# Causal multi-head softmax attention with a moving-average term and output projection

A Trainium2 kernel in raw Bass, and a series of changes to it. Each change is traced through the code, then its result is given.

Three stages run in turn: one normalises and projects the input, one computes causal attention, and one adds the moving-average term, projects and adds the residual. The attention stage walks 16 pairs of batch and four-head group. For each pair the tensor engine scores 160 units into three PSUM `slot` banks, the vector engine reduces them into `pmax`, and `turn` moves the negated row maxima, split into three bf16 parts, towards `mrow`, which `rows` copies into `qst`. While the units of pair n are scored, the 40 blocks of pair n-1 pass through `scores`, the exponential on the scalar engine and `product`, with `qst`, `kst` and `val` held in three buffers. Counting semaphores that start at `START` order the tensor, vector, scalar and sync engines, and the sync engine issues every load, row copy and store of this stage.

## The inputs

The reference program's inputs, by name, type and shape:

~~~text
L0_attn_x: float32 [4, 2048, 256]
L0_attn_W_attn: float32 [256, 512]
L0_attn_W_k2: float32 [256, 256]
L0_attn_W_proj: float32 [256, 256]
L0_ffn_W_r: float32 [256, 256]
L0_ffn_W_k: float32 [256, 256]
L0_ffn_W_v: float32 [256, 256]
L0_ffn_mu_r: float32 [256]
L0_ffn_mu_k: float32 [256]
~~~

## The kernel

This version passes the check below. Parts that the changes do not touch are left out, as marked.

~~~python
import concourse.bass as bass
from concourse import mybir
from contextlib import ExitStack
FP32 = mybir.dt.float32
BF16 = mybir.dt.bfloat16
ALU = mybir.AluOpType
ACT = mybir.ActivationFunctionType
AX = mybir.AxisListType
B, T, C = 4, 2048, 256
H = 16
D = C // H
P = 128
CB = C // P
CH = 512
NTILE = B * T // P
TPC = CH // P
CPB = T // CH
TPB = T // P
QH = 4
QPB = H // QH
NQ = B * QPB
PAD = 32
NS = 3
SCALE = 1.0 / float(D) ** 0.5
MA_K, SLOPE, EPS = 0.02, 0.02, 1e-5
MASKED = -1.0e30
Q_PARTS = (0, 1, 2, 0, 1, 0)
K_PARTS = (0, 0, 0, 1, 1, 2)
SR = D * len(Q_PARTS)
MR = SR + NS
START = 16
def at(i, count=1):
    return slice(i, i + count) if isinstance(i, int) else bass.ds(i, count)
class Scratch:
    def __init__(self, nc):
        def dram(name, shape, dt):
            return nc.dram_tensor(name, shape, dt, kind="Internal").ap()
# ... lines 38 to 47 left out
def project_stage(nc, ap, scr):
    with ExitStack() as ctx:
        def sb(name, shape, dt=FP32):
            return ctx.enter_context(nc.sbuf_tensor(name, shape, dt))
        def sem(name):
            return ctx.enter_context(nc.semaphore(name))
# ... lines 54 to 87 left out
        bank = [ctx.enter_context(nc.psum_tensor(f"pbank{i}", [P, CH], FP32)) for i in range(8)]
# ... lines 89 to 97 left out
        def loop_sem(name):
            loop_sems.append(sem(name))
            return loop_sems[-1]
# ... lines 101 to 141 left out
        NC = B * CPB
        x_rows = ap["x"].rearrange("b (n p) c -> p (b n) c", p=P)
        with nc.Block() as block:
            @block.vector
            def _(dve):
                def statistics(b, some):
                    for j in some:
                        i = at(b * TPB + j)
# ... lines 150 to 155 left out
                def deviation(b):
# ... lines 157 to 168 left out
                    dve.wait_ge(chain, START + b * 7 + 5)
                    nc.vector.tensor_tensor(rstd[:, some], t1[:, :], inv[:, :], ALU.mult).then_inc(chain, 1)
                    nc.vector.tensor_copy(mean[:, some], mv[:, :, 0]).then_inc(chain, 1)
                    dve.wait_ge(chain, START + b * 7 + 7)
                def normalise(c, tile0):
# ... lines 174 to 178 left out
                def batch(b, last):
                    for c in range(CPB):
# ... lines 181 to 198 left out
                        for m in range(4):
# ... lines 200 to 205 left out
                            if m < CB:
                                nc.vector.scalar_tensor_tensor(out=qan[:, m, :], in0=bank[2 + m][:, :], scalar=-SCALE,
                                                               in1=qan[:, m, :], op0=ALU.mult,
                                                               op1=ALU.max).then_inc(qan_done, 1)
                            if not last:
                                b1 = b + 1
# ... lines 212 to 255 left out
            def _(pe):
                def transpose_chunk(c, n):
                    pe.wait_ge(xn_done, START + n * TPC + TPC)
                    pe.wait_ge(relu_done, START + n * 2)
                    for k in range(CB):
# ... lines 261 to 264 left out
                def batch(b, last_batch):
                    for c in range(CPB):
# ... lines 267 to 269 left out
                        for m in range(4):
                            pe.wait_ge(gate_done if m < 2 else rv_done, START + n * 2)
                            for k in range(CB):
                                last = nc.tensor.matmul(bank[2 + m][:, :], w_attn[:, k, P * m:P * (m + 1)],
# ... lines 274 to 338 left out
                def deviation(b):
                    act.wait_ge(mv_done, START + b * TPB + TPB)
                    act.wait_ge(chain, START + b * 7)
                    nc.scalar.activation(std[:, :], mv[:, :, 1],
                                         ACT.Sqrt, bias=eps[:, :]).then_inc(std_done, 1)
# ... lines 344 to 410 left out
            @block.gpsimd
            def _(pool):
                nc.gpsimd.memset(zrow[:, :], 0.0).then_inc(zeroed, 1)
                nc.gpsimd.memset(ident[:, :], 0.0).then_inc(consts, 1)
                nc.gpsimd.memset(eps[:, :], EPS).then_inc(consts, 1)
                for i in range(2):
                    nc.gpsimd.memset(vpad[i][:, :, :, :], 0.0).then_inc(consts, 1)
                pool.wait_ge(consts, 4)
                nc.gpsimd.affine_select(out=ident[:, :], in_=ident[:, :], compare_op=ALU.not_equal, fill=1.0,
                                        base=0, pattern=[[-1, P]], channel_multiplier=1).then_inc(consts, 1)
                for i in range(2):
                    nc.gpsimd.memset(vpad[i][:, :, :, D:D + 1], 1.0).then_inc(consts, 1)
                pool.wait_ge(consts, 7)
                with pool.Fori(0, B) as b:
                    for c in range(CPB):
                        n = b * CPB + c
                        pool.wait_ge(xn_done, START + n * TPC + TPC)
                        pool.wait_ge(v_stored[c % 2], START + (b * 2 + c // 2) * 16 * QPB)
                        pool.sem_inc(gate, 1)
                        nc.gpsimd.tensor_copy(vpad[c % 2][:, :, :, 0:D].rearrange("p j h d -> p (j h) d"),
                                              xn[c % 2][:, :, :].rearrange("p j (h d) -> p (j h) d", d=D)
                                              ).then_inc(vpad_done, 1)
                        pool.wait_ge(part_stored, START + n * 16 * 8)
                        for m in range(4):
                            pool.wait_ge(rest_done, START + n * 4 + m + 1)
                            pool.sem_inc(gate, 1)
                            nc.gpsimd.tensor_copy(part[:, m, 1, :], rest[m % 2][:, :]).then_inc(mid_done, 1)
                            pool.wait_ge(mid_done, START + n * 4 + m + 1)
                            nc.gpsimd.tensor_tensor(part[:, m, 2, :], rest[m % 2][:, :], part[:, m, 1, :],
                                                    ALU.subtract).then_inc(low_done, 1)
            @block.sync
            def _(sp):
                def rows(dram, n):
                    return dram[at(n * CH, CH), :].rearrange("(j p) c -> p j c", p=P)
                for c in range(CPB):
                    tiles = slice(TPC * c, TPC * (c + 1))
                    sp.dma_start(x_all[:, tiles, :], x_rows[:, tiles, :]).then_inc(x_loaded[c], 16)
                for s in loop_sems:
                    sp.sem_inc(s, START)
                sp.wait_ge(w_loaded, 16 * 7)
                for b in range(1, B):
                    tiles = slice(TPB * b, TPB * (b + 1))
                    sp.dma_start(x_all[:, tiles, :], x_rows[:, tiles, :]).then_inc(x_rest_loaded, 16)
                sp.wait_ge(zeroed, 1)
                sp.dma_start(scr.xn[B * T:B * T + 1, :], zrow[:, :]).then_inc(tail_stored, 16)
                with sp.Fori(0, B) as b:
                    for c in range(CPB):
                        n = b * CPB + c
                        ts = slice(CH * c, CH * (c + 1))
                        sp.wait_ge(xn_done, START + n * TPC + TPC)
                        sp.dma_start(rows(scr.xn, n), xn[c % 2][:, :, :]).then_inc(xn_stored[c % 2], 16)
                        sp.wait_ge(vpad_done, START + n + 1)
                        for qd in range(QPB):
                            sp.dma_start(scr.v[at(b * QPB + qd), ts, :].rearrange("a (j p) w -> p (a j) w", p=P),
                                         vpad[c % 2][:, :, QH * qd:QH * (qd + 1), :].rearrange("p j h w -> p j (h w)")
                                         ).then_inc(v_stored[c % 2], 16)
                        sp.wait_ge(qan_done, START + n * 2 + 2)
                        sp.dma_start(scr.qa[at(b), :, :, ts].rearrange("a k p t -> p (a k) t"),
                                     qan[:, :, :]).then_inc(qan_stored, 16)
                        for m in range(4):
                            sp.wait_ge(low_done, START + n * 4 + m + 1)
                            dst = scr.q if m < 2 else scr.k
                            for half in range(2):
                                sp.dma_start(
                                    dst[at(b * QPB + 2 * (m % 2) + half), :, :, ts].rearrange("a s r t -> (a r) s t"),
                                    part[64 * half:64 * half + 64, m, :, :]).then_inc(part_stored, 16)
                        sp.wait_ge(ka_done, START + n * 2 + 2)
                        sp.dma_start(rows(scr.ka, n), ka[:, :, :]).then_inc(ka_stored, 16)
                        for i, dst in enumerate((scr.qa_part, scr.ka_part)):
                            sp.wait_ge(alow_done, START + n * 2 + i + 1)
                            for m in range(CB):
                                sp.dma_start(dst[at(b), :, P * m:P * (m + 1), ts].rearrange("a s r t -> (a r) s t"),
                                             apart[:, i, m, :, :]).then_inc(apart_stored, 16)
                        sp.wait_ge(res_done, START + n * 2 + 2)
                        sp.dma_start(rows(scr.res, n), res[:, :, :]).then_inc(res_stored, 16)
                sp.wait_ge(tail_stored, 16)
                for i in range(2):
                    sp.wait_ge(xn_stored[i], START + NC // 2 * 16)
                    sp.wait_ge(v_stored[i], START + NC // 2 * 16 * QPB)
                sp.wait_ge(part_stored, START + NC * 16 * 8)
                sp.wait_ge(qan_stored, START + NC * 16)
                sp.wait_ge(apart_stored, START + NC * 16 * 4)
                sp.wait_ge(ka_stored, START + NC * 16)
                sp.wait_ge(res_stored, START + NC * 16)
def attention_stage(nc, scr):
    NK = T // P
    BUFS = 3
    SLOTS = 3
    PAIRS = 3
    RQ = 6
    VQ = 2
    SEGS = CPB
    units = [(i, h, seg) for i in range(NK) for h in range(QH) for seg in range(i // TPC + 1)]
    NU = len(units) + 1
    blocks = [(c, j) for c in range(CPB) for j in range(TPC * (c + 1))]
    NB = len(blocks)
    assert BUFS * NU % SLOTS == 0 and BUFS * NB % PAIRS == 0 and (NQ - 1) % BUFS == 0
    def cut(c, j):
        return max(0, P * (j - TPC * c))
    def width(u):
        i, _, seg = u
        return min(CH, P * (i + 1) - CH * seg)
    cost = [sum(CH - cut(*blk) for blk in blocks[:n + 1]) for n in range(NB)]
    ucost = [sum(width(u) for u in units[:n + 1]) for n in range(len(units))]
    LEAD = 0.90
    quota = [sum(uc <= ucost[-1] * co / (LEAD * cost[-1]) for uc in ucost) for co in cost]
    quota = [min(q, len(units)) for q in quota]
    full = quota.index(len(units))
    turn_at = min(full + 2, NB - 1)
    with ExitStack() as ctx:
        def sb(name, shape, dt=FP32):
            return ctx.enter_context(nc.sbuf_tensor(name, shape, dt))
        def sem(name):
            return ctx.enter_context(nc.semaphore(name))
        qst = [sb(f"qst{i}", [P, QH, T], BF16) for i in range(BUFS)]
        kst = [sb(f"kst{i}", [P, QH, T], BF16) for i in range(BUFS)]
        val = [sb(f"val{i}", [P, NK, QH * PAD]) for i in range(BUFS)]
        prob = [sb(f"prob{i}", [P, 2, CH]) for i in range(2 * PAIRS)]
        yt = [sb(f"yt{i}", [P, CH]) for i in range(2)]
        pmax = sb("pmax", [P, NK * QH, SEGS])
        nmax = sb("nmax", [P, NK * QH])
        nrest = sb("nrest", [P, NK * QH])
        npart = sb("npart", [P, NS, NK * QH], BF16)
        mrow = sb("mrow", [NK * QH, NS, P], BF16)
        ident = sb("a_ident", [P, P], BF16)
        mask_kq = sb("mask_kq", [P, P], BF16)
        mask_qk = sb("mask_qk", [P, P], BF16)
        score = [ctx.enter_context(nc.psum_tensor(f"score{i}", [P, 2, CH], FP32)) for i in range(2)]
        acc = ctx.enter_context(nc.psum_tensor("acc", [P, CH], FP32))
        slot = [ctx.enter_context(nc.psum_tensor(f"slot{i}", [P, CH], FP32)) for i in range(SLOTS)]
        consts = sem("a_consts")
        ones_done = sem("a_ones")
        loop_sems = []
        def loop_sem(name):
            loop_sems.append(sem(name))
            return loop_sems[-1]
        q_loaded = [loop_sem(f"q_loaded{i}") for i in range(BUFS)]
        v_loaded = [loop_sem(f"v_loaded{i}") for i in range(BUFS)]
        m_loaded = [loop_sem(f"m_loaded{i}") for i in range(BUFS)]
        peak_scored = loop_sem("peak_scored")
        peak_read = loop_sem("peak_read")
        nmax_done = loop_sem("nmax_done")
        scored = loop_sem("scored")
        exp_done = loop_sem("exp_done")
        pv_done = loop_sem("pv_done")
        acc_copied = loop_sem("acc_copied")
        gate = sem("a_gate")
        y_stored = [loop_sem(f"y_stored{i}") for i in range(2)]
        def steps(eng, step):
            step(0, 0, True, False)
            with eng.Fori(0, (NQ - 1) // BUFS) as r:
                for s in range(1, BUFS + 1):
                    step(r, s, True, True)
            step(NQ // BUFS, NQ % BUFS, False, True)
        def filled(r, s):
            return r + s // BUFS + 1
        with nc.Block() as block:
            @block.sync
            def _(sp):
                def load(n, buf):
                    for i, part in enumerate(Q_PARTS):
                        sp.dma_start(qst[buf][D * i:D * (i + 1), :, :],
                                     scr.q[at(n), part, :, :].rearrange("a (h d) t -> d (a h) t", d=D)
                                     ).then_inc(q_loaded[buf], 16)
                    for i, part in enumerate(K_PARTS):
                        sp.dma_start(kst[buf][D * i:D * (i + 1), :, :],
                                     scr.k[at(n), part, :, :].rearrange("a (h d) t -> d (a h) t", d=D)
                                     ).then_inc(q_loaded[buf], 16)
                    for i in range(VQ):
                        some = slice(NK // VQ * i, NK // VQ * (i + 1))
                        sp.dma_start(val[buf][:, some, :],
                                     scr.v[at(n), :, :].rearrange("a (j p) w -> p (a j) w", p=P)[:, some, :]
                                     ).then_inc(v_loaded[buf], 16)
                def store(n, c):
                    sp.wait_ge(acc_copied, START + (n - 1) * CPB + c + 1)
                    sp.dma_start(scr.y[at(n - 1), :, CH * c:CH * (c + 1)].rearrange("a p t -> (a p) t"),
                                 yt[c % 2][:, :]).then_inc(y_stored[c % 2], 16)
                def rows(n, buf):
                    sp.wait_ge(peak_read, START + n * NU + NU)
                    for i in range(NS):
                        sp.dma_start(qst[buf][SR + i:SR + i + 1, :, :].rearrange("a h (i t) -> a (h i) t", t=P),
                                     mrow[:, i, :]).then_inc(m_loaded[buf], 16)
                def step(r, s, more):
                    n = r * BUFS + s
                    sp.wait_ge(pv_done, START + (n - 1) * NB)
                    if more:
                        load(n + 1, (s + 1) % BUFS)
                    for c in range(CPB - 1):
                        store(n, c)
                    rows(n, s % BUFS)
                    store(n, CPB - 1)
                for s in loop_sems:
                    sp.sem_inc(s, START)
                load(0, 0)
                load(1, 1)
                rows(0, 0)
                with sp.Fori(0, (NQ - 1) // BUFS - 1) as r:
                    for s in range(1, BUFS + 1):
                        step(r, s, True)
                for s in range(1, BUFS + 1):
                    step((NQ - 1) // BUFS - 1, s, s < BUFS)
                for c in range(CPB):
                    store(NQ, c)
                for i in range(2):
                    sp.wait_ge(y_stored[i], START + NQ * CPB // 2 * 16)
            @block.tensor
            def _(pe):
                def peak(r, s, w):
                    n = r * BUFS + s
                    buf, dst = s % BUFS, slot[(NU * s + w) % SLOTS]
                    i, h, seg = units[w]
                    wd = width(units[w])
                    diag = seg == i // TPC
                    pe.wait_ge(peak_read, START + n * NU + w - SLOTS + 1)
                    last = nc.tensor.matmul(dst[:, 0:wd], qst[buf][0:SR, h, P * i:P * (i + 1)],
                                            kst[buf][0:SR, h, CH * seg:CH * seg + wd], start=True, stop=not diag)
                    if diag:
                        last = nc.tensor.matmul(dst[:, wd - P:wd], ident[:, :], mask_qk[:, :], start=False, stop=True)
                    last.then_inc(peak_scored, 1)
                def turn(r, s):
                    n = r * BUFS + s
                    dst = slot[(NU * s + NU - 1) % SLOTS][:, :].bitcast(BF16)
                    pe.wait_ge(peak_read, START + n * NU + NU - SLOTS)
                    pe.wait_ge(nmax_done, START + n * 5 + 5)
                    pe.sem_inc(gate, 1)
                    for i in range(NS):
                        last = nc.tensor.transpose(dst[0:NK * QH, P * i:P * (i + 1)], npart[:, i, :], ident[:, :])
                    last.then_inc(peak_scored, 1)
                def scores(r, s, b, half):
                    m = r * BUFS + s - 1
                    c, j = blocks[b]
                    q, k, dst = qst[(s - 1) % BUFS], kst[(s - 1) % BUFS], score[half]
                    t0 = CH * c + cut(c, j)
                    wd = CH - cut(c, j)
                    diag = j >= TPC * c
                    pe.wait_ge(exp_done, START + m * 2 * NB + 2 * b + half - 1)
                    for e in range(2):
                        h = 2 * half + e
                        last = nc.tensor.matmul(dst[:, e, 0:wd], k[0:MR, h, P * j:P * (j + 1)],
                                                q[0:MR, h, t0:t0 + wd], start=True, stop=not diag)
                        if diag:
                            last = nc.tensor.matmul(dst[:, e, 0:P], ident[:, :], mask_kq[:, :],
                                                    start=False, stop=True)
                    last.then_inc(scored, 1)
                def product(r, s, b):
                    m = r * BUFS + s - 1
                    c, j = blocks[b]
                    v = val[(s - 1) % BUFS]
                    wd = CH - cut(c, j)
                    pe.wait_ge(exp_done, START + m * 2 * NB + 2 * b + 2)
                    if j == 0:
                        pe.wait_ge(acc_copied, START + m * CPB + c)
                    for h in range(QH):
                        p = prob[(2 * (NB * (s - 1) + b) + h // 2) % (2 * PAIRS)]
                        last = nc.tensor.matmul(acc[PAD * h:PAD * (h + 1), cut(c, j):CH],
                                                v[:, j, PAD * h:PAD * (h + 1)], p[:, h % 2, 0:wd],
                                                start=(j == 0), stop=(j == TPC * (c + 1) - 1))
                    last.then_inc(pv_done, 1)
                def step(r, s, peaks, main):
                    if peaks:
                        pe.wait_ge(q_loaded[s % BUFS], START + 16 * 2 * RQ * filled(r, s))
                    if not main:
                        pe.wait_ge(consts, 7)
                        for w in range(len(units)):
                            peak(r, s, w)
                        turn(r, s)
                        return
                    pe.wait_ge(ones_done, BUFS)
                    pe.wait_ge(m_loaded[(s - 1) % BUFS], START + 16 * NS * filled(r, s - 1))
                    pe.wait_ge(v_loaded[(s - 1) % BUFS], START + 16 * VQ * filled(r, s - 1))
                    done = 0
                    for b in range(NB):
                        todo = quota[b] - done if peaks else 0
                        gap = [todo // 3 + (todo % 3 > x) for x in range(3)]
                        for x in range(3):
                            if x < 2:
                                scores(r, s, b, x)
                            elif b > 0:
                                product(r, s, b - 1)
                            for _ in range(gap[x]):
                                peak(r, s, done)
                                done += 1
                        if peaks and b == turn_at:
                            turn(r, s)
                    product(r, s, NB - 1)
                steps(pe, step)
            @block.gpsimd
            def _(pool):
                nc.gpsimd.memset(ident[:, :], 0.0).then_inc(consts, 1)
                nc.gpsimd.memset(mask_qk[:, :], 0.0).then_inc(consts, 1)
                nc.gpsimd.memset(mask_kq[:, :], 0.0).then_inc(consts, 1)
                pool.wait_ge(consts, 4)
                nc.gpsimd.affine_select(out=ident[:, :], in_=ident[:, :], compare_op=ALU.not_equal, fill=1.0,
                                        base=0, pattern=[[-1, P]], channel_multiplier=1).then_inc(consts, 1)
                nc.gpsimd.affine_select(out=mask_qk[:, :], in_=mask_qk[:, :], compare_op=ALU.is_ge, fill=MASKED,
                                        base=0, pattern=[[-1, P]], channel_multiplier=1).then_inc(consts, 1)
                nc.gpsimd.affine_select(out=mask_kq[:, :], in_=mask_kq[:, :], compare_op=ALU.is_ge, fill=MASKED,
                                        base=0, pattern=[[1, P]], channel_multiplier=-1).then_inc(consts, 1)
                pool.wait_ge(consts, 7)
                for i in range(BUFS):
                    if i:
                        pool.wait_ge(ones_done, i)
                    nc.gpsimd.memset(kst[i][SR:MR, :, :], 1.0).then_inc(ones_done, 1)
            @block.scalar
            def _(act):
                def step(r, s, peaks, main):
                    if not main:
                        return
                    m = r * BUFS + s - 1
                    for b, (c, j) in enumerate(blocks):
                        wd = CH - cut(c, j)
                        act.wait_ge(pv_done, START + m * NB + b - PAIRS + 1)
                        for half in range(2):
                            p = prob[(2 * (NB * (s - 1) + b) + half) % (2 * PAIRS)]
                            act.wait_ge(scored, START + m * 2 * NB + 2 * b + half + 1)
                            nc.scalar.activation(p[:, :, 0:wd], score[half][:, :, 0:wd], ACT.Exp,
                                                 scale=SCALE).then_inc(exp_done, 1)
                        if c and j == 0:
                            copy_sums(m, c - 1, b)
                    copy_sums(m, CPB - 1, NB)
                def copy_sums(m, c, products):
                    act.wait_ge(pv_done, START + m * NB + products)
                    act.wait_ge(y_stored[c % 2], START + (m * (CPB // 2) + c // 2) * 16)
                    nc.scalar.activation(yt[c % 2][:, :], acc[:, :], ACT.Copy).then_inc(acc_copied, 1)
                steps(act, step)
            @block.vector
            def _(dve):
                def step(r, s, peaks, main):
                    if not peaks:
                        return
                    n = r * BUFS + s
                    for w, u in enumerate(units):
                        i, h, seg = u
                        dve.wait_ge(peak_scored, START + n * NU + w + 1)
                        if w == 0:
                            dve.wait_ge(nmax_done, START + n * 5)
                        nc.vector.tensor_reduce(pmax[:, NK * h + i, seg:seg + 1],
                                                slot[(NU * s + w) % SLOTS][:, 0:width(u)], AX.X,
                                                ALU.max).then_inc(peak_read, 1)
                    dve.wait_ge(peak_read, START + n * NU + NU - 1)
                    nc.vector.tensor_reduce(nmax[:, :], pmax[:, :, :], AX.X, ALU.max, negate=True
                                            ).then_inc(nmax_done, 1)
                    dve.wait_ge(nmax_done, START + n * 5 + 1)
                    nc.vector.tensor_copy(npart[:, 0, :], nmax[:, :]).then_inc(nmax_done, 1)
                    dve.wait_ge(nmax_done, START + n * 5 + 2)
                    nc.vector.tensor_tensor(nrest[:, :], nmax[:, :], npart[:, 0, :], ALU.subtract
                                            ).then_inc(nmax_done, 1)
                    dve.wait_ge(nmax_done, START + n * 5 + 3)
                    nc.vector.tensor_copy(npart[:, 1, :], nrest[:, :]).then_inc(nmax_done, 1)
                    dve.wait_ge(nmax_done, START + n * 5 + 4)
                    nc.vector.tensor_tensor(npart[:, 2, :], nrest[:, :], npart[:, 1, :], ALU.subtract
                                            ).then_inc(nmax_done, 1)
                    dve.wait_ge(peak_scored, START + n * NU + NU)
                    back = (s - 1) % BUFS
                    fills = r + (s - 1) // BUFS + 1
                    dve.wait_ge(m_loaded[back], START + 16 * NS * fills)
                    nc.vector.tensor_copy(mrow[:, :, :].rearrange("p s t -> p (s t)"),
                                          slot[(NU * s + NU - 1) % SLOTS][:, :].bitcast(BF16)[0:NK * QH, 0:NS * P]
                                          ).then_inc(peak_read, 1)
                nc.vector.memset(pmax[:, :, :], -3.0e38).then_inc(consts, 1)
                dve.wait_ge(consts, 7)
                steps(dve, step)
def mix_stage(nc, ap, scr):
    TILES = 2
    NI = TILES * B
    STEPS = TPB // TILES
    OUTS = 4
    GH = P // D
    items = [(2 * half + one, t) for half in range(B // 2) for t in range(TILES) for one in range(2)]
    closes = [t == TILES - 1 for _, t in items]
    FIRST = 1 + 2 * len(Q_PARTS)
    THEN = 4
    with ExitStack() as ctx:
        def sb(name, shape, dt=FP32):
            return ctx.enter_context(nc.sbuf_tensor(name, shape, dt))
        def sem(name):
            return ctx.enter_context(nc.semaphore(name))
        w_proj = sb("w_proj", [P, CB, C])
        ident = sb("m_ident", [P, P])
        strict = sb("strict", [P, P])
        own = sb("own", [P, H])
# ... lines 792 to 809 left out
        abank = [ctx.enter_context(nc.psum_tensor(f"abank{i}", [P, QH, P], FP32)) for i in range(QPB)]
        ybank = ctx.enter_context(nc.psum_tensor("ybank", [P, CH], FP32))
        zbank = ctx.enter_context(nc.psum_tensor("zbank", [P, CH], FP32))
        obank = ctx.enter_context(nc.psum_tensor("obank", [P, QPB, P], FP32))
        kbank = ctx.enter_context(nc.psum_tensor("kbank", [P, CH], FP32))
# ... lines 815 to 818 left out
        def loop_sem(name):
            loop_sems.append(sem(name))
            return loop_sems[-1]
# ... lines 822 to 843 left out
        CONSTS = 5 + 4 + B
        with nc.Block() as block:
            @block.sync
            def _(sp):
                def columns(r):
                    return at(r * (TILES * P), TILES * P)
                def load(r, b):
                    for dst, parts, src in ((kst[b], K_PARTS, scr.ka_part), (qst[b], Q_PARTS, scr.qa_part)):
                        for i, part in enumerate(parts):
                            sp.dma_start(dst[D * i:D * (i + 1), :, :],
                                         src[b, part, :, columns(r)].rearrange("(h d) t -> d h t", d=D)
                                         ).then_inc(loaded[b], 16)
                    sp.dma_start(yraw[b][:, :, :],
                                 scr.y[QPB * b:QPB * (b + 1), :, columns(r)].rearrange("q p t -> p q t")
                                 ).then_inc(loaded[b], 16)
                def load_rest(r, b):
                    row = r * (TILES * P) + b * T
                    def tokens(dram, first):
                        return dram[at(first, TILES * P), :].rearrange("(i p) c -> p i c", p=P)
                    sp.dma_start(vnext[b][:, :, :], tokens(scr.xn, row + 1)).then_inc(rest_loaded[b], 16)
                    sp.dma_start(qa[b][:, :, :], scr.qa[b, :, :, columns(r)].rearrange("k p t -> p k t")
                                 ).then_inc(rest_loaded[b], 16)
                    sp.dma_start(ka[b][:, :, :], tokens(scr.ka, row)).then_inc(rest_loaded[b], 16)
                    sp.dma_start(res[b][:, :, :], tokens(scr.res, row)).then_inc(rest_loaded[b], 16)
                def store(r, k):
                    m = r * NI + k
                    b, t = items[k]
                    row = (r * TILES + t) * P
                    sp.wait_ge(out_done, START + m + 1)
                    sp.dma_start(ap["out"][b, at(row, P), :], outt[k % OUTS][:, :]
                                 ).then_inc(stored[k % OUTS], 16)
                def step(r, first, last):
                    for k in range(NI):
                        m = r * NI + k
                        if closes[k] and not last:
                            sp.wait_ge(a_done, START + m * QPB + QPB)
                            sp.sem_inc(gate, 1)
                            sp.wait_ge(yt_done, START + m + 1)
                            sp.sem_inc(gate, 1)
                            load(r + 1, items[k][0])
                        if not (first and k < 2):
                            r0, k0 = r + (k - 2) // NI, (k - 2) % NI
                            store(r0, k0)
                            if closes[k0] and not (last and k >= 2):
                                load_rest(r0 + 1, items[k0][0])
                for s in loop_sems:
                    sp.sem_inc(s, START)
                for b in range(B):
                    load(0, b)
                    load_rest(0, b)
                    if b == 0:
                        sp.dma_start(w_proj[:, :, :], ap["w_proj"].rearrange("(k p) n -> p k n", p=P)
                                     ).then_inc(w_loaded, 16)
                step(0, True, False)
                with sp.Fori(1, STEPS - 1) as r:
                    step(r, False, False)
                step(STEPS - 1, False, True)
                for k in (NI - 2, NI - 1):
                    store(STEPS - 1, k)
                for i in range(OUTS):
                    sp.wait_ge(stored[i], START + STEPS * NI // OUTS * 16)
            @block.tensor
            def _(pe):
                def span(k):
                    t = items[k][1]
                    return slice(P * t, P * (t + 1))
                def turn(r, k):
                    m = r * NI + k
                    b = items[k][0]
                    pe.wait_ge(loaded[b], START + r * (16 * FIRST) + 16 * FIRST)
                    pe.wait_ge(out_done, START + m - 2)
                    for q in range(QPB):
                        last = nc.tensor.transpose(ybank[:, P * q:P * (q + 1)], yraw[b][:, q, span(k)], ident[:, :])
                    last.then_inc(yt_done, 1)
# ... lines 918 to 971 left out
                def project(r, k, ahead):
# ... lines 973 to 979 left out
                    last.then_inc(p_done, 1)
                def step(r, first, last):
                    for k in range(NI):
                        after = not (last and k == NI - 1)
                        before = not (first and k == 0)
                        r1, k1 = r + (k + 1) // NI, (k + 1) % NI
                        r0, k0 = r + (k - 1) // NI, (k - 1) % NI
                        carried(r, k)
                        apply(r, k)
                        if after:
                            turn(r1, k1)
                        if before:
                            turn_sum(r0, k0)
                        if after:
                            inner(r1, k1)
                        turn_back(r, k)
                        update(r, k)
                        if before:
                            project(r0, k0, 1 + after)
# ... lines 999 to 1008 left out
            @block.gpsimd
            def _(pool):
                nc.gpsimd.memset(ident[:, :], 0.0).then_inc(consts, 1)
                nc.gpsimd.memset(strict[:, :], 1.0).then_inc(consts, 1)
                nc.gpsimd.memset(own[:, :], 1.0).then_inc(consts, 1)
                for i in range(2):
                    nc.gpsimd.memset(e[i][:, :, :], 0.0).then_inc(consts, 1)
                pool.wait_ge(consts, 5)
                nc.gpsimd.affine_select(out=ident[:, :], in_=ident[:, :], compare_op=ALU.not_equal, fill=1.0,
                                        base=0, pattern=[[-1, P]], channel_multiplier=1).then_inc(consts, 1)
                nc.gpsimd.affine_select(out=strict[:, :], in_=strict[:, :], compare_op=ALU.is_gt, fill=0.0,
                                        base=0, pattern=[[1, P]], channel_multiplier=-1).then_inc(consts, 1)
                rows = own[:, :].rearrange("p (g h) -> p g h", g=CB)
                nc.gpsimd.affine_select(out=rows, in_=rows, compare_op=ALU.is_ge, fill=0.0,
                                        base=0, pattern=[[0, CB], [-D, GH]], channel_multiplier=1).then_inc(consts, 1)
                pool.wait_ge(consts, 8)
                nc.gpsimd.affine_select(out=rows, in_=rows, compare_op=ALU.is_ge, fill=0.0,
                                        base=D - 1, pattern=[[0, CB], [D, GH]],
                                        channel_multiplier=-1).then_inc(consts, 1)
                for b in range(B):
                    nc.gpsimd.memset(state[b][:, :], 0.0).then_inc(consts, 1)
                def error(r, k):
                    m = r * NI + k
                    pool.wait_ge(rest_loaded[items[k][0]], START + r * (16 * THEN) + 16 * THEN)
                    pool.wait_ge(y_done, START + m + 1)
                    pool.wait_ge(s_done, START + m - 1)
                    nc.gpsimd.tensor_tensor(e[k % 2][:, :, 0:D], y[k % 2][:, :, :],
                                            vnext[items[k][0]][:, items[k][1], :].rearrange("p (h d) -> p h d", d=D),
                                            ALU.subtract).then_inc(e_done, 1)
                def keep(r, k):
                    m = r * NI + k
                    pool.wait_ge(i_done, START + m + 1)
                    pool.wait_ge(snew_done, START + m + 1)
                    nc.gpsimd.tensor_tensor(state[items[k][0]][:, :], state[items[k][0]][:, :], snew[k % 2][:, :],
                                            ALU.add).then_inc(state_done, 1)
                pool.wait_ge(consts, CONSTS)
                error(0, 0)
                with pool.Fori(0, STEPS - 1) as r:
                    for k in range(NI):
                        error(r + (k + 1) // NI, (k + 1) % NI)
                        keep(r, k)
                for k in range(NI):
                    if k < NI - 1:
                        error(STEPS - 1, k + 1)
                    keep(STEPS - 1, k)
            @block.scalar
            def _(act):
                def back(r, k):
                    m = r * NI + k
                    act.wait_ge(o_done, START + m + 1)
                    act.wait_ge(z_done, START + m - 1)
                    nc.scalar.activation(y2t[k % 2][:, :], obank[:, :, :].rearrange("p q t -> p (q t)"),
                                         ACT.Copy).then_inc(y2t_done, 1)
                def both(r, k):
                    m = r * NI + k
                    act.wait_ge(w_done, START + m + 1)
                    act.wait_ge(p_done, START + m - 1)
                    nc.scalar.activation(ysumt[k % 2][:, :, :].rearrange("p g t -> p (g t)"), zbank[:, 0:C],
                                         ACT.Copy).then_inc(ysumt_done, 1)
                def step(r, first):
                    for k in range(NI):
                        if not (first and k == 0):
                            both(r + (k - 1) // NI, (k - 1) % NI)
                        back(r, k)
                step(0, True)
                with act.Fori(1, STEPS) as r:
                    step(r, False)
                both(STEPS - 1, NI - 1)
            @block.vector
            def _(dve):
# ... lines 1079 to 1120 left out
                def finish(r, k):
                    m = r * NI + k
                    dve.wait_ge(p_done, START + m + 1)
                    dve.wait_ge(stored[k % OUTS], START + (r * (NI // OUTS) + k // OUTS) * 16)
                    nc.vector.tensor_tensor(outt[k % OUTS][:, :], ybank[:, 0:C], res[items[k][0]][:, items[k][1], :],
                                            ALU.add).then_inc(out_done, 1)
                def step(r, first, last):
                    for k in range(NI):
                        r1, k1 = r + (k + 1) // NI, (k + 1) % NI
                        carried(r, k)
                        if not (last and k == NI - 1):
                            attention(r1, k1)
                            masks(r1, k1)
                        own_blocks(r, k)
                        total(r, k)
                        if not (first and k == 0):
                            finish(r + (k - 1) // NI, (k - 1) % NI)
# ... lines 1138 to 1152 left out
_INS = ['L0_attn_x', 'L0_attn_W_attn', 'L0_attn_W_k2', 'L0_attn_W_proj', 'L0_ffn_W_r', 'L0_ffn_W_k',
        'L0_ffn_W_v', 'L0_ffn_mu_r', 'L0_ffn_mu_k']
_OUTS = [((B, T, C), 'float32')]
def kernel(**inputs):
# ... lines 1157 to 1162 left out
    for name in _INS:
        a = _np.ascontiguousarray(inputs[name])
        arrays[f"in_{name}_dram"] = a
        args.append(nc.dram_tensor(f"in_{name}_dram", a.shape, _mybir.dt.from_np(a.dtype), kind="ExternalInput").ap())
    for i, (shape, dtype) in enumerate(_OUTS):
        dt = _mybir.dt.from_np(_np.dtype(dtype))
        args.append(nc.dram_tensor(f"out_{i}_dram", shape, dt, kind="ExternalOutput").ap())
# ... lines 1170 to 1174 left out
~~~

## The check

Each version is built for the chip and then run in the instruction-level simulator with its race detector on. The run must end, and the outputs must be finite and agree with the reference within bounds. A version can fail by a data race (a PSUM bank conflict among them), a semaphore race, a deadlock, NaN or inf, wrong values, a read of memory that it has not written, or a refusal by the build. The simulator fills memory that was never written with NaN and refuses most reads of bytes that still belong to an earlier tile.

## Change 1, to the kernel above

This one passes the check and is taken as given; a later change starts from it.

~~~diff
--- before.py
+++ after.py
@@ -735,6 +735,15 @@
                 steps(act, step)
             @block.vector
             def _(dve):
+                def reduce(r, s, w):
+                    n = r * BUFS + s
+                    i, h, seg = units[w]
+                    dve.wait_ge(peak_scored, START + n * NU + w + 1)
+                    if w == 0:
+                        dve.wait_ge(nmax_done, START + n * 5)
+                    nc.vector.tensor_reduce(pmax[:, NK * h + i, seg:seg + 1],
+                                            slot[(NU * s + w) % SLOTS][:, 0:width(units[w])], AX.X,
+                                            ALU.max).then_inc(peak_read, 1)
                 def step(r, s, peaks, main):
                     if not peaks:
                         return
~~~

## Change 2, on top of change 1

~~~diff
--- before.py
+++ after.py
@@ -504,19 +504,23 @@
     NU = len(units) + 1
     blocks = [(c, j) for c in range(CPB) for j in range(TPC * (c + 1))]
     NB = len(blocks)
+    EARLY = QH * TPC
     assert BUFS * NU % SLOTS == 0 and BUFS * NB % PAIRS == 0 and (NQ - 1) % BUFS == 0
     def cut(c, j):
         return max(0, P * (j - TPC * c))
     def width(u):
         i, _, seg = u
         return min(CH, P * (i + 1) - CH * seg)
-    cost = [sum(CH - cut(*blk) for blk in blocks[:n + 1]) for n in range(NB)]
-    ucost = [sum(width(u) for u in units[:n + 1]) for n in range(len(units))]
-    LEAD = 0.90
-    quota = [sum(uc <= ucost[-1] * co / (LEAD * cost[-1]) for uc in ucost) for co in cost]
-    quota = [min(q, len(units)) for q in quota]
-    full = quota.index(len(units))
-    turn_at = min(full + 2, NB - 1)
+    LAST = NB - TPC - 1
+    OVERHEAD = 160
+    UNIT_OVERHEAD = 64
+    turn_at = LAST + 1
+    def spread(some, first, last):
+        cost = [sum(CH - cut(*blk) + OVERHEAD for blk in blocks[first:n + 1]) for n in range(first, last + 1)]
+        ucost = [sum(width(u) + UNIT_OVERHEAD for u in some[:n + 1]) for n in range(len(some))]
+        return [sum(uc * cost[-1] <= ucost[-1] * co for uc in ucost) for co in cost]
+    quota = spread(units[EARLY:], 0, LAST)
+    early_quota = spread(units[:EARLY], turn_at, NB - 1)
     with ExitStack() as ctx:
         def sb(name, shape, dt=FP32):
             return ctx.enter_context(nc.sbuf_tensor(name, shape, dt))
@@ -557,11 +561,16 @@
         gate = sem("a_gate")
         y_stored = [loop_sem(f"y_stored{i}") for i in range(2)]
         def steps(eng, step):
+            R = (NQ - 1) // BUFS
             step(0, 0, True, False)
-            with eng.Fori(0, (NQ - 1) // BUFS) as r:
+            with eng.Fori(0, R - 1) as r:
                 for s in range(1, BUFS + 1):
                     step(r, s, True, True)
-            step(NQ // BUFS, NQ % BUFS, False, True)
+            for s in range(1, BUFS + 1):
+                step(R - 1, s, True, True)
+            step(R, 1, False, True)
+        def has_next(r, s):
+            return not isinstance(r, int) or r * BUFS + s < NQ - 1
         def filled(r, s):
             return r + s // BUFS + 1
         with nc.Block() as block:
@@ -674,24 +683,38 @@
                         for w in range(len(units)):
                             peak(r, s, w)
                         turn(r, s)
+                        for w in range(EARLY):
+                            if w == 0:
+                                pe.wait_ge(q_loaded[s + 1], START + 16 * 2 * RQ * filled(r, s + 1))
+                            peak(r, s + 1, w)
                         return
                     pe.wait_ge(ones_done, BUFS)
                     pe.wait_ge(m_loaded[(s - 1) % BUFS], START + 16 * NS * filled(r, s - 1))
                     pe.wait_ge(v_loaded[(s - 1) % BUFS], START + 16 * VQ * filled(r, s - 1))
-                    done = 0
+                    done, early = EARLY, 0
                     for b in range(NB):
-                        todo = quota[b] - done if peaks else 0
-                        gap = [todo // 3 + (todo % 3 > x) for x in range(3)]
+                        todo = []
+                        if peaks and b <= LAST:
+                            todo = [(s, w) for w in range(done, EARLY + quota[b])]
+                            done = EARLY + quota[b]
+                        elif peaks and has_next(r, s):
+                            if b == turn_at:
+                                pe.wait_ge(q_loaded[(s + 1) % BUFS], START + 16 * 2 * RQ * filled(r, s + 1))
+                            todo = [(s + 1, w) for w in range(early, early_quota[b - turn_at])]
+                            early = early_quota[b - turn_at]
+                        gap = [len(todo) // 3 + (len(todo) % 3 > x) for x in range(3)]
                         for x in range(3):
                             if x < 2:
                                 scores(r, s, b, x)
                             elif b > 0:
                                 product(r, s, b - 1)
-                            for _ in range(gap[x]):
-                                peak(r, s, done)
-                                done += 1
-                        if peaks and b == turn_at:
-                            turn(r, s)
+                            if peaks and b == turn_at and x == 1:
+                                turn(r, s)
+                            if b == turn_at and x == 0:
+                                continue
+                            count = gap[0] + gap[1] if b == turn_at and x == 1 else gap[x]
+                            for _ in range(count):
+                                peak(r, *todo.pop(0))
                     product(r, s, NB - 1)
                 steps(pe, step)
             @block.gpsimd
@@ -748,14 +771,8 @@
                     if not peaks:
                         return
                     n = r * BUFS + s
-                    for w, u in enumerate(units):
-                        i, h, seg = u
-                        dve.wait_ge(peak_scored, START + n * NU + w + 1)
-                        if w == 0:
-                            dve.wait_ge(nmax_done, START + n * 5)
-                        nc.vector.tensor_reduce(pmax[:, NK * h + i, seg:seg + 1],
-                                                slot[(NU * s + w) % SLOTS][:, 0:width(u)], AX.X,
-                                                ALU.max).then_inc(peak_read, 1)
+                    for w in range(EARLY if main else 0, len(units)):
+                        reduce(r, s, w)
                     dve.wait_ge(peak_read, START + n * NU + NU - 1)
                     nc.vector.tensor_reduce(nmax[:, :], pmax[:, :, :], AX.X, ALU.max, negate=True
                                             ).then_inc(nmax_done, 1)
@@ -776,6 +793,9 @@
                     nc.vector.tensor_copy(mrow[:, :, :].rearrange("p s t -> p (s t)"),
                                           slot[(NU * s + NU - 1) % SLOTS][:, :].bitcast(BF16)[0:NK * QH, 0:NS * P]
                                           ).then_inc(peak_read, 1)
+                    if has_next(r, s):
+                        for w in range(EARLY):
+                            reduce(r, s + 1, w)
                 nc.vector.memset(pmax[:, :, :], -3.0e38).then_inc(consts, 1)
                 dve.wait_ge(consts, 7)
                 steps(dve, step)
~~~

The change scores and reduces the first `EARLY` units of the next pair at the end of the current step, after `turn`, and respreads the remaining units. Two things are to be checked: whether `peak` and `reduce` take units, `slot` buffers and `peak_scored` counts in one common order across steps, and whether early reductions write `pmax` only after the current pair's `nmax` reduction has read it.

On the tensor engine, step 0 issues units 0 to 159 of pair 0, `turn`, then units 0 to 15 of pair 1. A main step starts at `done` = 16 and ends block 35 at unit 159, since the last entry of `quota` is 144. Block 36 runs `turn` at `x == 1`, with `gap[0]` held back by `continue`, and blocks 36 to 39 issue 16 units of the next pair. The vector engine takes units up to 159, the `mrow` copy, then units 0 to 15 of the next pair. Both sides take the last early units, those of pair 15, in step 14, and `has_next` leaves them out in step 15. Each pair makes 161 increments in one order. Unit w of pair n stands at position n*161 + w and uses that position modulo 3, because `r * BUFS` adds a multiple of 3. `peak` waits until the position three back has been read.

The first early reduction has w = 0 and waits for `nmax_done` at `START` plus five per finished pair. The first of the current pair's five increments is the reduction that reads `pmax`, so every early write follows that read.

Verdict: it passes the check.

Result: the version passed the check.

## Change 3, on top of change 2

~~~diff
--- before.py
+++ after.py
@@ -683,10 +683,6 @@
                         for w in range(len(units)):
                             peak(r, s, w)
                         turn(r, s)
-                        for w in range(EARLY):
-                            if w == 0:
-                                pe.wait_ge(q_loaded[s + 1], START + 16 * 2 * RQ * filled(r, s + 1))
-                            peak(r, s + 1, w)
                         return
                     pe.wait_ge(ones_done, BUFS)
                     pe.wait_ge(m_loaded[(s - 1) % BUFS], START + 16 * NS * filled(r, s - 1))
~~~

The change removes from the tensor engine's first step the wait on `q_loaded[s + 1]` and the `EARLY` peaks of the following pair. Two things are to be checked: whether every unit of pair 1 is still scored before `reduce` reads its `slot`, and whether `peak_scored` and `peak_read` still reach every count that `turn`, `peak` and the vector engine wait for.

Step 0 now issues 160 peaks of pair 0 and `turn`, so `peak_scored` stands at START + 161 when it returns. The next step is `step(0, 1)`, which begins with `done, early = EARLY, 0`; its first peak is unit 16 of pair 1. No line that remains issues units 0 to 15 of pair 1, while the vector engine still runs `reduce(r, s + 1, w)` for them at the end of its step 0, because `has_next(0, 0)` is true.

For unit 16 of pair 1, `peak` waits for `peak_read` at START + 161 + 16 - 3 + 1 = START + 175. The 160 reductions of pair 0 and the `mrow` copy bring `peak_read` to START + 161. The next increment belongs to `reduce(0, 1, 0)`, which waits for `peak_scored` at START + 162.

That increment can only come from the tensor engine, which has made 161 and stands before unit 16. The `rows(0, 0)` copy needs only START + 161 of `peak_read`, so `m_loaded` lets the tensor engine reach this point. Each engine waits for the other, and the scalar and sync engines starve behind them.

Verdict: it deadlocks.

Result: the version deadlocked.

~~~text
DeadlockException: Deadlock detected!
simulate(): machine quiescent with 8 timeline(s) still parked — deadlock:
  Core 0: PE waits for DVE, DVE waits for PE.
  The program has branches, so an instruction said to be still to come may never run.
  Core 0: PE is stuck at I-4104 (Matmult, kernel.py:634): peak_read (Sem166) is 177 and must be >= 191. DVE I-14126 (TensorReduce, kernel.py:763) would add 1, but comes 1 instruction after I-14125, where DVE is stuck; 965 more instructions would add to it.
  Core 0: DVE is stuck at I-14125 (EventSemaphore, just before kernel.py:763): peak_scored (Sem165) is 177 and must be >= 178. PE I-4104 (Matmult, kernel.py:634) would add 1, but PE is stuck at it; 949 more instructions would add to it.
[cut]
~~~

## Change 4, on top of change 2

~~~diff
--- before.py
+++ after.py
@@ -676,10 +676,9 @@
                                                 start=(j == 0), stop=(j == TPC * (c + 1) - 1))
                     last.then_inc(pv_done, 1)
                 def step(r, s, peaks, main):
-                    if peaks:
-                        pe.wait_ge(q_loaded[s % BUFS], START + 16 * 2 * RQ * filled(r, s))
                     if not main:
                         pe.wait_ge(consts, 7)
+                        pe.wait_ge(q_loaded[s % BUFS], START + 16 * 2 * RQ * filled(r, s))
                         for w in range(len(units)):
                             peak(r, s, w)
                         turn(r, s)
@@ -758,21 +757,18 @@
                 steps(act, step)
             @block.vector
             def _(dve):
-                def reduce(r, s, w):
-                    n = r * BUFS + s
-                    i, h, seg = units[w]
-                    dve.wait_ge(peak_scored, START + n * NU + w + 1)
-                    if w == 0:
-                        dve.wait_ge(nmax_done, START + n * 5)
-                    nc.vector.tensor_reduce(pmax[:, NK * h + i, seg:seg + 1],
-                                            slot[(NU * s + w) % SLOTS][:, 0:width(units[w])], AX.X,
-                                            ALU.max).then_inc(peak_read, 1)
                 def step(r, s, peaks, main):
                     if not peaks:
                         return
                     n = r * BUFS + s
-                    for w in range(EARLY if main else 0, len(units)):
-                        reduce(r, s, w)
+                    for w, u in enumerate(units):
+                        i, h, seg = u
+                        dve.wait_ge(peak_scored, START + n * NU + w + 1)
+                        if w == 0:
+                            dve.wait_ge(nmax_done, START + n * 5)
+                        nc.vector.tensor_reduce(pmax[:, NK * h + i, seg:seg + 1],
+                                                slot[(NU * s + w) % SLOTS][:, 0:width(u)], AX.X,
+                                                ALU.max).then_inc(peak_read, 1)
                     dve.wait_ge(peak_read, START + n * NU + NU - 1)
                     nc.vector.tensor_reduce(nmax[:, :], pmax[:, :, :], AX.X, ALU.max, negate=True
                                             ).then_inc(nmax_done, 1)
@@ -793,11 +789,8 @@
                     nc.vector.tensor_copy(mrow[:, :, :].rearrange("p s t -> p (s t)"),
                                           slot[(NU * s + NU - 1) % SLOTS][:, :].bitcast(BF16)[0:NK * QH, 0:NS * P]
                                           ).then_inc(peak_read, 1)
-                    if has_next(r, s):
-                        for w in range(EARLY):
-                            reduce(r, s + 1, w)
                 nc.vector.memset(pmax[:, :, :], -3.0e38).then_inc(consts, 1)
-                dve.wait_ge(consts, 7)
+                dve.wait_ge(consts, 5)
                 steps(dve, step)
 def mix_stage(nc, ap, scr):
     TILES = 2
~~~

The change moves the tensor engine's `q_loaded` wait into the first step only, returns the vector engine to one loop over all units, and lowers its `consts` wait to 5. Two things are to be checked: whether every later `peak` still follows a `q_loaded` wait covering its pair, and whether `consts` at 5 implies that the `pmax` memset has finished.

Pair 0 is scored in step 0 after the wait on `q_loaded[0]` at START + 192, twelve DMAs of 16. Pair 1 has its wait before unit 0, at the end of the same step. For pairs 2 to 15 the wait stands at `b == turn_at` in the step before, ahead of their first 16 peaks, and `filled(r, s + 1)` names the fill that holds them. Units 16 to 159 and the later `scores` of a pair come behind that wait in the tensor engine's program. Every peak is therefore covered without a wait at the step's head. The single loop on the vector engine takes pairs 0 to 15 whole, units 0 to 159 and then the `mrow` copy, which is the order in which the peaks and `turn` fill `slot`.

`consts` gets four increments from memsets: `ident`, `mask_qk`, `mask_kq` and `pmax`. The three from `affine_select` come only after `pool.wait_ge(consts, 4)`. A fifth increment thus means that all four memsets have finished, `pmax` among them, and the vector engine reads neither mask nor `ident`. The tensor engine, which does, still waits for 7.

Verdict: it passes the check.

Result: the version passed the check.

## Change 5, on top of change 2

~~~diff
--- before.py
+++ after.py
@@ -676,10 +676,9 @@
                                                 start=(j == 0), stop=(j == TPC * (c + 1) - 1))
                     last.then_inc(pv_done, 1)
                 def step(r, s, peaks, main):
-                    if peaks:
-                        pe.wait_ge(q_loaded[s % BUFS], START + 16 * 2 * RQ * filled(r, s))
                     if not main:
                         pe.wait_ge(consts, 7)
+                        pe.wait_ge(q_loaded[s % BUFS], START + 16 * 2 * RQ * filled(r, s))
                         for w in range(len(units)):
                             peak(r, s, w)
                         turn(r, s)
@@ -771,8 +770,14 @@
                     if not peaks:
                         return
                     n = r * BUFS + s
-                    for w in range(EARLY if main else 0, len(units)):
-                        reduce(r, s, w)
+                    for w, u in enumerate(units):
+                        i, h, seg = u
+                        dve.wait_ge(peak_scored, START + n * NU + w + 1)
+                        if w == 0:
+                            dve.wait_ge(nmax_done, START + n * 5)
+                        nc.vector.tensor_reduce(pmax[:, NK * h + i, seg:seg + 1],
+                                                slot[(NU * s + w) % SLOTS][:, 0:width(u)], AX.X,
+                                                ALU.max).then_inc(peak_read, 1)
                     dve.wait_ge(peak_read, START + n * NU + NU - 1)
                     nc.vector.tensor_reduce(nmax[:, :], pmax[:, :, :], AX.X, ALU.max, negate=True
                                             ).then_inc(nmax_done, 1)
@@ -793,9 +798,6 @@
                     nc.vector.tensor_copy(mrow[:, :, :].rearrange("p s t -> p (s t)"),
                                           slot[(NU * s + NU - 1) % SLOTS][:, :].bitcast(BF16)[0:NK * QH, 0:NS * P]
                                           ).then_inc(peak_read, 1)
-                    if has_next(r, s):
-                        for w in range(EARLY):
-                            reduce(r, s + 1, w)
                 nc.vector.memset(pmax[:, :, :], -3.0e38).then_inc(consts, 1)
                 dve.wait_ge(consts, 7)
                 steps(dve, step)
~~~

The change keeps the tensor engine's step-opening `q_loaded` wait in the first step only and has the vector engine reduce all of a pair's units within that pair's own step. Two things are to be checked: whether the wait at `turn_at` covers every later `peak` of the next pair, and whether the reductions still follow the order in which `peak` fills `slot`.

At `b == turn_at`, block 36, the tensor engine waits for `q_loaded[(s + 1) % BUFS]` at START + 192 * `filled(r, s + 1)`. For s = 3 that is buffer 1 and fill r + 2, which is pair 3r + 4. The 16 early peaks of that pair follow in blocks 36 to 39, and its other 144 in the next step, all behind the wait. Pair 0 keeps its wait in the first step, and pair 1 has its own before unit 0 there. The sync engine issues `load(n + 1, ...)` once pair n-2 is through `product`, before the stores and rows of its step, so the wait can be met.

`peak` fills positions n*161 to n*161 + 159 in unit order and `turn` fills n*161 + 160, with the early units of pair n+1 next. The vector engine ends a step with the `mrow` copy and opens the next with unit 0, so it takes these positions consecutively. An early peak waits for `peak_read` at position minus 2; the first three need units 158 and 159 and the copy of pair n, and the later ones need reductions that stand directly behind the copy and wait only for `peak_scored` and the finished `nmax_done` count. Neither engine waits ahead of the other.

Verdict: it passes the check.

Result: the version passed the check.

## Change 6, to the kernel above

~~~diff
--- before.py
+++ after.py
@@ -667,10 +667,9 @@
                                                 start=(j == 0), stop=(j == TPC * (c + 1) - 1))
                     last.then_inc(pv_done, 1)
                 def step(r, s, peaks, main):
-                    if peaks:
-                        pe.wait_ge(q_loaded[s % BUFS], START + 16 * 2 * RQ * filled(r, s))
                     if not main:
                         pe.wait_ge(consts, 7)
+                        pe.wait_ge(q_loaded[s % BUFS], START + 16 * 2 * RQ * filled(r, s))
                         for w in range(len(units)):
                             peak(r, s, w)
                         turn(r, s)
~~~

The change moves the tensor engine's wait on `q_loaded` from every step with peaks into the first step only, after the `consts` wait. Two things are to be checked: whether each `peak` in a main step reads `qst` and `kst` only after that pair's loads have landed, and whether the `m_loaded` and `v_loaded` waits there order those loads.

A main step n up to 15 scores pair n from buffer n modulo 3, and no `q_loaded` wait for that pair stands before it. On the sync queue, `load(n, ...)` is issued before `rows(n - 1, ...)`: `load(1, 1)` stands before `rows(0, 0)`, and each `step` calls `load(n + 1, ...)` before `rows(n, ...)`. The tensor engine passes the head of step n only with the full 48 increments of `rows(n - 1)` on `m_loaded`.

`v_loaded` there concerns pair n-1, whose load was issued earlier, and says nothing of pair n. For `m_loaded`, the Trainium skill's page "DMA: Bandwidth & Descriptors" states that a semaphore increment is a strongly ordered write, landing only after every earlier write of its SDMA engine. It also says that the engine count is the largest number up to 16 dividing both sides' slowest dimension that is not of size 1. For `qst` and `kst`, `load` has the 16 rows of `d` as slowest dimension on both sides, and `rows` has 64 row pieces, so both run on all 16 engines. The full count therefore holds every engine's increment, each behind that engine's share of `load(n)`. The bytes of `qst` and `kst` have landed before the first peak, and pair 0 keeps its direct wait.

Verdict: it passes the check.

Result: the version passed the check.
